# Phase 1 zeroing of the layer-1 accumulators, phase 3 gather index prefetch and gather/scatter interleave, and phase 4 pipeline depths

A Trainium2 kernel in raw Bass, reviewed for correctness before it was run.

## The reference

~~~python
import numpy as np
import jax
import jax.numpy as jnp
def _softmax(x, axis=-1):
    return jax.nn.softmax(x, axis=axis)
def _gelu(x):
    return jax.nn.gelu(x, approximate=True)
def _silu(x):
    return jax.nn.silu(x)
def _sigmoid(x):
    return jax.nn.sigmoid(x)
def _layernorm(x, axis=-1, eps=1e-05):
    m = jnp.mean(x, axis=axis, keepdims=True)
    v = jnp.var(x, axis=axis, keepdims=True)
    return (x - m) / jnp.sqrt(v + eps)
def _scatter_add(tgt, idx, src, axis=0):
    return tgt.at[idx].add(src)
def _segment_sum(src, seg, n):
    return jax.ops.segment_sum(src, seg, n)
kernel_name = 'mk_gnn_resnorm_d2_gnn_r64_40e1db'
def setup_inputs(seed: int=0):
    np.random.seed(seed)
    _w = jnp.asarray
    def _rec_inputs():
        import jax
        import jax.numpy as jnp
        _gk = jax.random.key(seed)
        x = -0.0009044 + 1 * jax.random.normal(jax.random.fold_in(_gk, 1), (100000, 32), jnp.float32)
        src = jax.random.randint(jax.random.fold_in(_gk, 2), (25000,), 0, 100000, jnp.int32)
        dst = jnp.minimum((100000 * jax.random.uniform(jax.random.fold_in(_gk, 3), (25000,)) ** 2.0).astype(jnp.int32), 99999)
        _o = jnp.argsort(dst, stable=True)
        src = src[_o]
        dst = dst[_o]
        edge_attr_3 = 0.000844983 + 0.999762 * jax.random.normal(jax.random.fold_in(_gk, 11), (25000, 3), jnp.float32)
        edge_weight = jax.random.uniform(jax.random.fold_in(_gk, 13), (25000,), jnp.float32, 0.0, 1)
        edge_weight1 = jax.random.uniform(jax.random.fold_in(_gk, 14), (25000, 1), jnp.float32, 0.0, 1)
        return (x, src, dst, edge_attr_3, edge_weight, edge_weight1)
    x, src, dst, edge_attr_3, edge_weight, edge_weight1 = _rec_inputs()
    def _L0_gnn_setup():
        import jax, jax.numpy as jnp
        import numpy as np
        N = 50000
        E = 25000
        D = 32
        H = 32
        key = jax.random.key(seed)
        ks = jax.random.split(key, 12)
        inputs = jax.random.normal(ks[0], (N, D), dtype=jnp.float32)
        e = jax.random.uniform(ks[1], (E, 1), dtype=jnp.float32)
        edge_index = jax.random.randint(ks[2], (2, E), 0, N, dtype=jnp.int64)
        s = 0.05
        W1 = jax.random.normal(ks[3], (3 * D, H), dtype=jnp.float32) * s
        b1 = jnp.zeros((H,), dtype=jnp.float32)
        W2 = jax.random.normal(ks[4], (H, H), dtype=jnp.float32) * s
        b2 = jnp.zeros((H,), dtype=jnp.float32)
        W3 = jax.random.normal(ks[5], (H, H), dtype=jnp.float32) * s
        b3 = jnp.zeros((H,), dtype=jnp.float32)
        W4 = jax.random.normal(ks[6], (H, H), dtype=jnp.float32) * s
        b4 = jnp.zeros((H,), dtype=jnp.float32)
        return {'inputs': inputs, 'e': e, 'edge_index': edge_index, 'W1': W1, 'b1': b1, 'W2': W2, 'b2': b2, 'W3': W3, 'b3': b3, 'W4': W4, 'b4': b4}
    _L0_gnn_all = _L0_gnn_setup()
    _L0_gnn_in = {k: v for k, v in _L0_gnn_all.items() if k in ('W1', 'b1', 'W2', 'b2', 'W3', 'b3', 'W4', 'b4')}
    del _L0_gnn_all
    def _L1_gnn_setup():
        import jax, jax.numpy as jnp
        import numpy as np
        from math import factorial, pi, sqrt
        MUL = 8
        RS = [(MUL, 0), (MUL, 1)]
        N_NODES = 20000
        N_EDGES = 10000
        FEAT_DIM = sum((m * (2 * l + 1) for m, l in RS))
        R_DIM = sum((mo * mi * (2 * min(lo, li) + 1) for mo, lo in RS for mi, li in RS))
        HIDDEN = 64
        def _cg(j1, j2, j3, m1, m2, m3):
            if m1 + m2 != m3:
                return 0.0
            f = factorial
            pre = sqrt((2 * j3 + 1) * f(j3 + j1 - j2) * f(j3 - j1 + j2) * f(j1 + j2 - j3) / f(j1 + j2 + j3 + 1))
            pre *= sqrt(f(j3 + m3) * f(j3 - m3) * f(j1 - m1) * f(j1 + m1) * f(j2 - m2) * f(j2 + m2))
            kmin = max(0, j2 - j3 - m1, j1 - j3 + m2)
            kmax = min(j1 + j2 - j3, j1 - m1, j2 + m2)
            s = 0.0
            for k in range(kmin, kmax + 1):
                s += (-1) ** k / (f(k) * f(j1 + j2 - j3 - k) * f(j1 - m1 - k) * f(j2 + m2 - k) * f(j3 - j2 + m1 + k) * f(j3 - j1 - m2 + k))
            return pre * s
        def _w3j_complex(l1, l2, l3):
            w = np.zeros((2 * l1 + 1, 2 * l2 + 1, 2 * l3 + 1))
            for m1 in range(-l1, l1 + 1):
                for m2 in range(-l2, l2 + 1):
                    m3 = -(m1 + m2)
                    if abs(m3) <= l3:
                        w[m1 + l1, m2 + l2, m3 + l3] = (-1) ** (l1 - l2 - m3) / sqrt(2 * l3 + 1) * _cg(l1, l2, l3, m1, m2, -m3)
            return w
        def _A(l):
            A = np.zeros((2 * l + 1, 2 * l + 1), dtype=complex)
            A[l, l] = 1.0
            for m in range(1, l + 1):
                A[l + m, l + m] = (-1) ** m / sqrt(2)
                A[l + m, l - m] = 1.0 / sqrt(2)
                A[l - m, l - m] = 1j / sqrt(2)
                A[l - m, l + m] = -1j * (-1) ** m / sqrt(2)
            return A
        def real_w3j(l1, l2, l3):
            wc = _w3j_complex(l1, l2, l3).astype(complex)
            wr = np.einsum('abc,ma,nb,oc->mno', wc, _A(l1).conj(), _A(l2).conj(), _A(l3).conj())
            i = int(np.argmax(np.abs(wr)))
            ph = wr.flat[i] / abs(wr.flat[i])
            wr = wr / ph
            assert np.abs(wr.imag).max() < 1e-10
            return np.real(wr).astype(np.float32)
        _W3J = {}
        for _mo, _lo in RS:
            for _mi, _li in RS:
                for _lf in range(abs(_lo - _li), _lo + _li + 1):
                    if (_lo, _lf, _li) not in _W3J:
                        _W3J[_lo, _lf, _li] = jnp.asarray(real_w3j(_lo, _lf, _li))
        _NORM = []
        for _mo, _lo in RS:
            _num = sum((mi * (2 * min(_lo, li) + 1) for mi, li in RS))
            _NORM.append(sqrt(4.0 * pi) * sqrt(2.0 * _lo + 1.0) / sqrt(_num))
        _F_OFFS = [0] + list(np.cumsum([mi * (2 * li + 1) for mi, li in RS]))
        def spherical_harmonics(rel_vec):
            r = rel_vec / jnp.linalg.norm(rel_vec, axis=-1, keepdims=True)
            x, y, z = (r[:, 0], r[:, 1], r[:, 2])
            y0 = jnp.full_like(x, 0.5 / sqrt(pi))[:, None]
            c1 = sqrt(3.0 / (4.0 * pi))
            y1 = c1 * jnp.stack([y, z, x], axis=-1)
            c2a = 0.5 * sqrt(15.0 / pi)
            c2b = 0.25 * sqrt(5.0 / pi)
            c2c = 0.25 * sqrt(15.0 / pi)
            y2 = jnp.stack([c2a * x * y, c2a * y * z, c2b * (3.0 * z * z - 1.0), c2a * x * z, c2c * (x * x - y * y)], axis=-1)
            return jnp.concatenate([y0, y1, y2], axis=-1)
        key = jax.random.key(seed)
        ks = jax.random.split(key, 6)
        features = jax.random.normal(ks[0], (N_NODES, FEAT_DIM), dtype=jnp.float32)
        abs_distances = jax.random.uniform(ks[1], (N_EDGES,), dtype=jnp.float32, minval=0.1, maxval=1.0)
        rel_vec = jax.random.normal(ks[2], (N_EDGES, 3), dtype=jnp.float32)
        edge_index = jax.random.randint(ks[3], (2, N_EDGES), 0, N_NODES, dtype=jnp.int32)
        w1 = jax.random.normal(ks[4], (1, HIDDEN), dtype=jnp.float32)
        b1 = jnp.zeros((HIDDEN,), jnp.float32)
        w2 = jax.random.normal(ks[5], (HIDDEN, R_DIM), dtype=jnp.float32) / sqrt(HIDDEN)
        b2 = jnp.zeros((R_DIM,), jnp.float32)
        return {'features': features, 'abs_distances': abs_distances, 'rel_vec': rel_vec, 'edge_index': edge_index, 'w1': w1, 'b1': b1, 'w2': w2, 'b2': b2}
    _L1_gnn_all = _L1_gnn_setup()
    _L1_gnn_in = {k: v for k, v in _L1_gnn_all.items() if k in ('w1', 'b1', 'w2', 'b2')}
    del _L1_gnn_all
    return {'x': x, 'src': src, 'dst': dst, 'edge_attr_3': edge_attr_3, 'edge_weight': edge_weight, 'edge_weight1': edge_weight1, 'L0_gnn_W1': _L0_gnn_in['W1'], 'L0_gnn_b1': _L0_gnn_in['b1'], 'L0_gnn_W2': _L0_gnn_in['W2'], 'L0_gnn_b2': _L0_gnn_in['b2'], 'L0_gnn_W3': _L0_gnn_in['W3'], 'L0_gnn_b3': _L0_gnn_in['b3'], 'L0_gnn_W4': _L0_gnn_in['W4'], 'L0_gnn_b4': _L0_gnn_in['b4'], 'L1_gnn_w1': _L1_gnn_in['w1'], 'L1_gnn_b1': _L1_gnn_in['b1'], 'L1_gnn_w2': _L1_gnn_in['w2'], 'L1_gnn_b2': _L1_gnn_in['b2']}
def reference(x, src, dst, edge_attr_3, edge_weight, edge_weight1, L0_gnn_W1, L0_gnn_b1, L0_gnn_W2, L0_gnn_b2, L0_gnn_W3, L0_gnn_b3, L0_gnn_W4, L0_gnn_b4, L1_gnn_w1, L1_gnn_b1, L1_gnn_w2, L1_gnn_b2):
    import jax
    import jax.numpy as jnp
    def _L0_gnn_ref(inputs, e, edge_index, W1, b1, W2, b2, W3, b3, W4, b4):
        import jax, jax.numpy as jnp
        import numpy as np
        N = 50000
        E = 25000
        D = 32
        H = 32
        x = inputs
        src = edge_index[0]
        dst = edge_index[1]
        ex1 = e * x[src]
        ex2 = e * x[dst]
        mi = jnp.zeros_like(x).at[dst].add(ex1)
        mo = jnp.zeros_like(x).at[src].add(ex2)
        h = jnp.concatenate([mi, mo, x], axis=1)
        h = jnp.tanh(h @ W1 + b1)
        h = jnp.tanh(h @ W2 + b2)
        h = jnp.tanh(h @ W3 + b3)
        return jnp.tanh(h @ W4 + b4)
    def _L1_gnn_ref(features, abs_distances, rel_vec, edge_index, w1, b1, w2, b2):
        import jax, jax.numpy as jnp
        import numpy as np
        from math import factorial, pi, sqrt
        MUL = 8
        RS = [(MUL, 0), (MUL, 1)]
        N_NODES = 20000
        N_EDGES = 10000
        FEAT_DIM = sum((m * (2 * l + 1) for m, l in RS))
        R_DIM = sum((mo * mi * (2 * min(lo, li) + 1) for mo, lo in RS for mi, li in RS))
        HIDDEN = 64
        def _cg(j1, j2, j3, m1, m2, m3):
            if m1 + m2 != m3:
                return 0.0
            f = factorial
            pre = sqrt((2 * j3 + 1) * f(j3 + j1 - j2) * f(j3 - j1 + j2) * f(j1 + j2 - j3) / f(j1 + j2 + j3 + 1))
            pre *= sqrt(f(j3 + m3) * f(j3 - m3) * f(j1 - m1) * f(j1 + m1) * f(j2 - m2) * f(j2 + m2))
            kmin = max(0, j2 - j3 - m1, j1 - j3 + m2)
            kmax = min(j1 + j2 - j3, j1 - m1, j2 + m2)
            s = 0.0
            for k in range(kmin, kmax + 1):
                s += (-1) ** k / (f(k) * f(j1 + j2 - j3 - k) * f(j1 - m1 - k) * f(j2 + m2 - k) * f(j3 - j2 + m1 + k) * f(j3 - j1 - m2 + k))
            return pre * s
        def _w3j_complex(l1, l2, l3):
            w = np.zeros((2 * l1 + 1, 2 * l2 + 1, 2 * l3 + 1))
            for m1 in range(-l1, l1 + 1):
                for m2 in range(-l2, l2 + 1):
                    m3 = -(m1 + m2)
                    if abs(m3) <= l3:
                        w[m1 + l1, m2 + l2, m3 + l3] = (-1) ** (l1 - l2 - m3) / sqrt(2 * l3 + 1) * _cg(l1, l2, l3, m1, m2, -m3)
            return w
        def _A(l):
            A = np.zeros((2 * l + 1, 2 * l + 1), dtype=complex)
            A[l, l] = 1.0
            for m in range(1, l + 1):
                A[l + m, l + m] = (-1) ** m / sqrt(2)
                A[l + m, l - m] = 1.0 / sqrt(2)
                A[l - m, l - m] = 1j / sqrt(2)
                A[l - m, l + m] = -1j * (-1) ** m / sqrt(2)
            return A
        def real_w3j(l1, l2, l3):
            wc = _w3j_complex(l1, l2, l3).astype(complex)
            wr = np.einsum('abc,ma,nb,oc->mno', wc, _A(l1).conj(), _A(l2).conj(), _A(l3).conj())
            i = int(np.argmax(np.abs(wr)))
            ph = wr.flat[i] / abs(wr.flat[i])
            wr = wr / ph
            assert np.abs(wr.imag).max() < 1e-10
            return np.real(wr).astype(np.float32)
        _W3J = {}
        for _mo, _lo in RS:
            for _mi, _li in RS:
                for _lf in range(abs(_lo - _li), _lo + _li + 1):
                    if (_lo, _lf, _li) not in _W3J:
                        _W3J[_lo, _lf, _li] = jnp.asarray(real_w3j(_lo, _lf, _li))
        _NORM = []
        for _mo, _lo in RS:
            _num = sum((mi * (2 * min(_lo, li) + 1) for mi, li in RS))
            _NORM.append(sqrt(4.0 * pi) * sqrt(2.0 * _lo + 1.0) / sqrt(_num))
        _F_OFFS = [0] + list(np.cumsum([mi * (2 * li + 1) for mi, li in RS]))
        def spherical_harmonics(rel_vec):
            r = rel_vec / jnp.linalg.norm(rel_vec, axis=-1, keepdims=True)
            x, y, z = (r[:, 0], r[:, 1], r[:, 2])
            y0 = jnp.full_like(x, 0.5 / sqrt(pi))[:, None]
            c1 = sqrt(3.0 / (4.0 * pi))
            y1 = c1 * jnp.stack([y, z, x], axis=-1)
            c2a = 0.5 * sqrt(15.0 / pi)
            c2b = 0.25 * sqrt(5.0 / pi)
            c2c = 0.25 * sqrt(15.0 / pi)
            y2 = jnp.stack([c2a * x * y, c2a * y * z, c2b * (3.0 * z * z - 1.0), c2a * x * z, c2c * (x * x - y * y)], axis=-1)
            return jnp.concatenate([y0, y1, y2], axis=-1)
        src, dst = (edge_index[0], edge_index[1])
        R = jax.nn.relu(abs_distances[:, None] @ w1 + b1) @ w2 + b2
        Y = spherical_harmonics(rel_vec)
        Fj = features[src]
        E = Fj.shape[0]
        msg_blocks = []
        r_off = 0
        for i, (mo, lo) in enumerate(RS):
            acc = jnp.zeros((E, mo, 2 * lo + 1), dtype=features.dtype)
            for j, (mi, li) in enumerate(RS):
                n_lf = 2 * min(lo, li) + 1
                sz = mo * mi * n_lf
                Rb = R[:, r_off:r_off + sz].reshape(E, mo, mi, n_lf)
                r_off += sz
                Fb = Fj[:, _F_OFFS[j]:_F_OFFS[j + 1]].reshape(E, mi, 2 * li + 1)
                for k, lf in enumerate(range(abs(lo - li), lo + li + 1)):
                    C = _W3J[lo, lf, li]
                    Yf = Y[:, lf * lf:(lf + 1) * (lf + 1)]
                    acc = acc + _NORM[i] * jnp.einsum('euv,ef,evi,ofi->euo', Rb[..., k], Yf, Fb, C)
            msg_blocks.append(acc.reshape(E, -1))
        msg = jnp.concatenate(msg_blocks, axis=-1)
        out = jnp.zeros((features.shape[0], msg.shape[1]), dtype=features.dtype)
        out = out.at[dst].add(msg)
        return out
    edge_index = jnp.stack([src, dst])
    x = _layernorm(x + _L0_gnn_ref(x, edge_weight1, edge_index, L0_gnn_W1, L0_gnn_b1, L0_gnn_W2, L0_gnn_b2, L0_gnn_W3, L0_gnn_b3, L0_gnn_W4, L0_gnn_b4), axis=-1)
    x = _layernorm(x + _L1_gnn_ref(x, edge_weight, edge_attr_3, edge_index, L1_gnn_w1, L1_gnn_b1, L1_gnn_w2, L1_gnn_b2), axis=-1)
    return x
_drawn_inputs = setup_inputs
def setup_inputs(seed=0):
    import zlib
    import numpy as np
    out = dict(_drawn_inputs(seed))
    spreads = {'L0_gnn_b1': (0.0, 0.8),
     'L0_gnn_b2': (0.0, 0.8),
     'L0_gnn_b3': (0.0, 0.339),
     'L0_gnn_b4': (0.0, 0.1),
     'L1_gnn_b1': (0.0, 0.289),
     'L1_gnn_b2': (0.0, 0.1)}
    factors = {'edge_weight1': 8.0, 'L0_gnn_W1': 8.0, 'L0_gnn_W2': 8.0, 'L0_gnn_W3': 6.836}
    for name, (base, spread) in spreads.items():
        noise = np.random.default_rng([zlib.crc32(name.encode()), seed]).standard_normal(out[name].shape)
        drawn = base * np.exp(spread * noise) if base else spread * noise
        out[name] = jnp.asarray(drawn.astype(out[name].dtype))
    for name, factor in factors.items():
        out[name] = (out[name] * factor).astype(out[name].dtype)
    return out
~~~

## The kernel before

This version passed the check below.

Parts that the change does not touch are left out, as marked.

~~~python
from contextlib import ExitStack
from math import sqrt
import concourse.bass as bass
from concourse import mybir
F32 = mybir.dt.float32
I32 = mybir.dt.int32
ALU = mybir.AluOpType
ACT = mybir.ActivationFunctionType
AX_X = mybir.AxisListType.X
P = 128
N, E, D = 100000, 25000, 32
J = 4
WIN = P * J
NW = -(-N // WIN)
NPAD = NW * WIN
NT = -(-E // P)
U = 7
NG = NT // U
HALF = NT // 2
BW = 4
NB = NW // BW
BC = BW * P
PAD_NODE = N + P
EPS = 1e-5
HID, RC = 64, 384
assert NT == NW and NG * U == NT and NG % 2 == 0 and NB * BW == NW and NB % 2 == 1
assert PAD_NODE + NT * P - E <= NPAD
C_00 = 0.25
C_10 = sqrt(3.0 / 32.0)
C_11_0 = sqrt(1.0 / 32.0)
C_11_1 = sqrt(3.0 / 64.0)
C_11_2 = 0.375
def count(g, per, off=0):
    i, k = g
    return i * (2 * per) + (k * per + off)
def slot_count(g, per):
    i, k = g
    return i * per + (k // 2 + 1) * per
def wait(eng, sem, value):
    if isinstance(value, int) and value <= 0:
        return
    eng.wait_ge(sem, value)
def over_pairs(eng, step, n):
# ... lines 44 to 48 left out
    if n % 2:
        step((n // 2 - 1, 2))
def staged(eng, stages, n):
    lag = len(stages)
    def step(s, ends=False):
        for k in reversed(range(lag)):
            if stages[k] and (not ends or 0 <= s[1] - k < n):
                stages[k]((s[0], s[1] - k))
    peeled = lag + 1 + (lag + 1) % 2
# ... lines 58 to 84 left out
def gnn_kernel(nc, x, src, dst, ea, ew, ew1, W1, b1, W2, b2, W3, b3, W4, b4, rw1, rb1, rw2, rb2, out):
    x_w = x.rearrange("(w p j) f -> p w (j f)", p=P, j=J)
    out_w = out.rearrange("(w p j) f -> p w (j f)", p=P, j=J)
    def dram(name):
        return nc.dram_tensor(name, (NPAD, D), F32, kind="Internal").ap()
    def windows(a):
        return a.rearrange("(w p j) f -> p w (j f)", p=P, j=J)
    acc_in, acc_out, xc_d, x1_d = dram("acc_in"), dram("acc_out"), dram("xc_d"), dram("x1_d")
    acc_l1 = [dram("acc_l1a"), dram("acc_l1b")]
    with ExitStack() as ctx:
        def sb(name, shape, dt=F32):
            return ctx.enter_context(nc.sbuf_tensor(name, shape, dt))
        phase_1, phase_2 = ExitStack(), ExitStack()
        def sb1(name, shape, dt=F32):
            return phase_1.enter_context(nc.sbuf_tensor(name, shape, dt))
        def sb2(name, shape, dt=F32):
            return phase_2.enter_context(nc.sbuf_tensor(name, shape, dt))
        def sem(name):
            return ctx.enter_context(nc.semaphore(name))
        def pair(make, name, *a):
            return [make(f"{name}{h}", *a) for h in range(2)]
        res = sb("res", [P, NW, P])
        ident = sb("ident", [P, P])
        lower = sb("lower", [P, P])
        zeros = sb("zeros", [P, 512])
        tr_i = sb("tr_i", [P, 1], I32)
        tr_f = sb("tr_f", [P, 1])
        key_f = sb("key_f", [P, 2, NT])
        key_i = sb("key_i", [P, 2, NT + U], I32)
        to_spare = sb("to_spare", [P, 2, NT])
        w1e = sb("w1e", [P, NT])
        dir5 = sb("dir5", [P, NT, 5])
        sdst_all = sb("sdst_all", [P, NT + U], I32)
        w1ab = sb("w1ab", [2 * D, D])
        w1c = sb("w1c", [P, P])
        wl = [sb(f"wl{n}", [P, P]) for n in range(3)]
        centre = sb("centre", [P, P])
        centred = sb("centred", [P, P])
        bias = sb("bias", [P, 4])
        rw1c = sb("rw1c", [HID, 2])
        rw_raw = sb("rw_raw", [HID + 1, RC])
        rw = sb("rw", [HID + 1, 24, 16])
        rw_t = sb("rw_t", [HID + 1, 8, 8])
        rows_d = pair(sb, "rows_d", [P, U, P], I32)
        gidx = pair(sb, "gidx", [P, 2, U], I32)
        sidx = pair(sb, "sidx", [P, 2, U], I32)
        gat = pair(sb, "gat", [P, 2, U, D])
        same = sb("same", [P, 2, U, P])
        idx_rows = sb1("idx_rows", [HALF, 2, 2, P], I32)
        val_rows = sb1("val_rows", [HALF, 6, 2, P])
        ea_rows = sb1("ea_rows", [HALF, 2, P * 3])
# ... lines 136 to 139 left out
        rinv = sb1("rinv", [P, NT])
        rows_s = pair(sb1, "rows_s", [P, U, P], I32)
        wmsg = sb1("wmsg", [P, 2, U, D])
        earlier = sb1("earlier", [P, 2, U, P])
# ... lines 144 to 160 left out
        rstd = sb("rstd", [P, BW * J])
        var = sb("var", [P, NB, BW * J])
        dev = sb("dev", [P, NB, BW * J])
        rsd = sb("rsd", [P, NB, BW * J])
        newton = pair(sb, "newton", [P, BW * J])
        hid = [pair(sb2, f"hid{n}_", [P, BC]) for n in range(4)]
# ... lines 167 to 181 left out
        psum = [ctx.enter_context(nc.psum_tensor(f"bank{n}", [P, 512], F32)) for n in range(8)]
# ... lines 183 to 265 left out
        def batch(b):
            return res[:, bass.ds(count(b, BW), BW), :]
        def rows(b):
            return batch(b).rearrange("p w (j f) -> p (w j) f", f=D)
        def small(a, b):
            return a[:, bass.ds(count(b, 1), 1), :].rearrange("p o n -> p (o n)")
        def landed_3(g, c, more=0):
            i, k = g
            in_pair = [(h + t) % 2 for h in range(k % 2 + 1) for t in range(U)].count(c)
            return i * (16 * U) + 16 * ((k // 2) * U + in_pair + more)
        N_WLD = 16 * (8 * J + 5)
        @block.sync
        def _(sp):
# ... lines 279 to 282 left out
            sp.dma_start(ea_rows[:, :, :], half(ea)).then_inc(s_eld, 16)
            sp.wait_ge(s_fill, 6)
            def load_1(g):
                h = g[1] % 2
                t0 = count(g, U)
                wait(sp, a_same, count(g, 2, -2))
                for rows, a in ((rows_s[h], src), (rows_d[h], dst)):
                    sp.dma_start(rows[:, :, :], a[bass.ds(t0, U), :].partition_broadcast(P)).then_inc(a_rows[h], 16)
                wait(sp, a_xt_p, count(g, 1, -1))
                wait(sp, a_xcen, count(g, 1, -1))
                sp.dma_start(xw[h][:, :, :], x_w[:, bass.ds(t0, U), :]).then_inc(a_xw[h], 16)
            sp.wait_ge(s_eld, 64)
            sp.sem_inc(s_first, 1)
            load_1((0, 0))
            for n, wt in enumerate((W1[2 * D:3 * D, :], W2, W3, W4)):
                for j in range(J):
                    s = slice(D * j, D * j + D)
                    sp.dma_start((w1c, *wl)[n][s, s], wt).then_inc(s_wld, 16)
            for n, b in enumerate((b1, b2, b3, b4)):
                for j in range(J):
                    sp.dma_start(bias[D * j:D * j + D, n:n + 1], b).then_inc(s_wld, 16)
            sp.dma_start(w1ab[:, :], W1[0:2 * D, :]).then_inc(s_wld, 16)
            sp.dma_start(rw1c[:, 0:1], rw1).then_inc(s_wld, 16)
            sp.dma_start(rw1c[:, 1:2], rb1).then_inc(s_wld, 16)
            sp.dma_start(rw_raw[0:HID, :], rw2).then_inc(s_wld, 16)
            sp.dma_start(rw_raw[HID:HID + 1, :], rb2).then_inc(s_wld, 16)
            def store_1(g):
                h = g[1] % 2
                sp.wait_ge(a_xcen, count(g, 1, 1))
                sp.dma_start(windows(xc_d)[:, bass.ds(count(g, U), U), :], xcen[h][:, :, :]).then_inc(a_xst[h], 16)
            def step_1(g):
                load_1((g[0], g[1] + 1))
                store_1(g)
            step_1((0, 0))
            with sp.Fori(0, NG // 2 - 1) as i:
                step_1((i, 1))
                step_1((i, 2))
            store_1((0, NG - 1))
            for a in acc_l1:
                sp.dma_start(a.rearrange("(p a c) f -> p a (c f)", p=P, c=16),
                             zeros[:, :].unsqueeze(1).broadcast_to([P, NPAD // P // 16, 512])).then_inc(s_zero1, 16)
            for h in range(2):
                sp.wait_ge(a_xst[h], 16 * NG // 2)
            for s in a_sc:
                sp.wait_ge(s, 16 * NT)
            def load_2(b):
                h = b[1] % 2
                ws = bass.ds(count(b, BW), BW)
                wait(sp, m_pre, count(b, 1, -1))
                for buf, a in ((ld_a[h], acc_in), (ld_b[h], acc_out)):
                    sp.dma_start(buf[:, :].rearrange("p (w c) -> p w c", w=BW), windows(a)[:, ws, :]).then_inc(m_ld[h], 16)
            def load_xc_2(b):
                h = b[1] % 2
                ws = bass.ds(count(b, BW), BW)
                wait(sp, m_y, count(b, 1, -1))
                sp.dma_start(ld_c[h][:, :].rearrange("p (w c) -> p w c", w=BW), windows(xc_d)[:, ws, :]).then_inc(m_xc[h], 16)
            def store_2(b):
                ws = bass.ds(count(b, BW), BW)
                sp.wait_ge(m_x1, count(b, 1, 1))
                sp.dma_start(windows(x1_d)[:, ws, :], res[:, ws, :]).then_inc(m_st, 16)
            staged(sp, [load_2, None, None, None, None, load_xc_2] + [None] * 4 + [store_2], NB)
            def load_3(g):
                h = g[1] % 2
                t0 = count(g, U)
                wait(sp, c_same, count(g, 1, -1))
                sp.dma_start(rows_d[h][:, :, :], dst[bass.ds(t0, U), :].partition_broadcast(P)).then_inc(c_rows[h], 16)
                wait(sp, c_ht, count(g, 1, -1))
                sp.dma_start(arow[h][:, :].rearrange("p (t q) -> p t q", t=U),
                             ew[bass.ds(t0, U), :].partition_broadcast(HID)).then_inc(c_arow[h], 16)
            over_pairs(sp, load_3, NG)
            for s in c_sc:
                sp.wait_ge(s, 16 * NT // 2)
            def load_4(b):
                h = b[1] % 2
                wait(sp, z_sum, count(b, 1, -1))
                for buf, a in ((ld_a[h], acc_l1[0]), (ld_b[h], acc_l1[1])):
                    sp.dma_start(buf[:, :].rearrange("p (w c) -> p w c", w=BW),
                                 windows(a)[:, bass.ds(count(b, BW), BW), :]).then_inc(z_ld[h], 16)
            def store_4(b):
                h = b[1] % 2
                sp.wait_ge(z_out, count(b, 1, 1))
                sp.dma_start(out_w[:, bass.ds(count(b, BW), BW), :],
                             ysq[h][:, :].rearrange("p (w c) -> p w c", w=BW)).then_inc(z_st[h], 16)
            staged(sp, [load_4] + [None] * 5 + [store_4], NB)
            sp.wait_ge(z_st[0], 16 * (NB // 2 + 1))
            sp.wait_ge(z_st[1], 16 * (NB // 2))
        @block.gpsimd
        def _(pool):
            pool.memset(ident[:, :], 0.0).then_inc(s_const, 1)
            pool.memset(lower[:, :], 1.0).then_inc(s_const, 1)
            pool.iota(tr_i[:, :], [[0, 1]], base=N, channel_multiplier=1).then_inc(s_const, 1)
            pool.wait_ge(s_const, 3)
            pool.affine_select(out=ident[:, :], in_=ident[:, :], compare_op=ALU.not_equal, fill=1.0, base=0,
                               pattern=[[-1, P]], channel_multiplier=1).then_inc(s_const, 1)
            pool.affine_select(out=lower[:, :], in_=lower[:, :], compare_op=ALU.is_gt, fill=0.0, base=0,
                               pattern=[[-1, P]], channel_multiplier=1).then_inc(s_const, 1)
            def gather(h, c, k, table, sem_):
                pool.indirect_dma_start(gat[h][:, c, k, :], None, table,
                                        bass.IndirectOffsetOnAxis(ap=gidx[h][:, c, k:k + 1], axis=0)).then_inc(sem_, 16)
            def scatter_1(g, c, k):
                h = g[1] % 2
                wait_here(pool, a_sc[c], count(g, 16 * U, 16 * k), s_passed)
                pool.indirect_dma_start((acc_in, acc_out)[c], bass.IndirectOffsetOnAxis(ap=sidx[h][:, 1 - c, k:k + 1], axis=0),
                                        pay[h][:, c, k, :], None, compute_op=ALU.add).then_inc(a_sc[c], 16)
            def ready_1(g):
                wait_here(pool, a_pay, count(g, 1, 1), s_passed)
                wait_here(pool, a_sidx, count(g, 1, 1), s_passed)
            def step_1(g, first=False):
                h = g[1] % 2
                before = (g[0], g[1] - 2)
                wait_here(pool, a_idx, count(g, 1, 1), s_passed)
                wait_here(pool, a_wmsg, count(g, 1, -1), s_passed)
                for k in range(U):
                    gather(h, 0, k, x, a_gat[h])
                    if not first:
                        if k == 0:
                            ready_1(before)
                        scatter_1(before, 0, k)
                    gather(h, 1, k, x, a_gat[h])
                    if not first:
                        scatter_1(before, 1, k)
            step_1((0, 0), first=True)
            step_1((0, 1), first=True)
            pool.wait_ge(s_zero, 32)
            step_1((0, 2))
            step_1((0, 3))
            with pool.Fori(0, NG // 2 - 2) as i:
                step_1((i, 4))
                step_1((i, 5))
            for g in (NG - 2, NG - 1):
                ready_1((0, g))
                for k in range(U):
                    scatter_1((0, g), 0, k)
                    scatter_1((0, g), 1, k)
            for s in a_sc:
                pool.wait_ge(s, 16 * NT)
            pool.wait_ge(a_xw1, 2 * NG)
            def step_2(b):
                h = b[1] % 2
                pool.wait_ge(m_ld[h], slot_count(b, 32))
                wait(pool, m_mm[0], count(b, 1, -1))
                pool.tensor_tensor(ld_a[h][:, :], ld_a[h][:, :], ld_b[h][:, :], ALU.add).then_inc(m_sum1, 1)
                pool.wait_ge(m_sum1, count(b, 1, 1))
                pool.tensor_tensor(pre[h][:, :].rearrange("p (w c) -> p w c", w=BW), ld_a[h][:, :].rearrange("p (w c) -> p w c", w=BW),
                                   res[:, bass.ds(count(b, BW), BW), :], ALU.add).then_inc(m_pre, 1)
            over_pairs(pool, step_2, NB)
            def scatter_3(g, k):
                h = g[1] % 2
                c = (h + k) % 2
                earlier_3 = [(h + a) % 2 for a in range(k)].count(c)
                wait_here(pool, c_sc[c], landed_3((g[0], g[1] - 1), c, earlier_3), s_passed)
                pool.indirect_dma_start(acc_l1[c], bass.IndirectOffsetOnAxis(ap=sidx[h][:, 0, k:k + 1], axis=0),
                                        pay1[h][:, k, :], None, compute_op=ALU.add).then_inc(c_sc[c], 16)
            def step_3(g, first=False):
                h = g[1] % 2
                before = (g[0], g[1] - 2)
                wait_here(pool, c_gidx, count(g, 1, 1), s_passed)
                wait_here(pool, c_fk, count(g, 1, -1), s_passed)
                for k in range(U):
                    gather(h, 0, k, x1_d, c_gat[h])
                    if not first:
                        if k == 0:
                            wait_here(pool, c_pay, count(before, 1, 1), s_passed)
                            wait_here(pool, c_sidx, count(before, 1, 1), s_passed)
                        scatter_3(before, k)
            pool.wait_ge(m_st, 16 * NB)
            pool.wait_ge(s_zero1, 32)
            step_3((0, 0), first=True)
            step_3((0, 1), first=True)
            step_3((0, 2))
            step_3((0, 3))
            with pool.Fori(0, NG // 2 - 2) as i:
                step_3((i, 4))
                step_3((i, 5))
            pool.wait_ge(c_pay, NG)
            pool.wait_ge(c_sidx, NG)
            for g in (NG - 2, NG - 1):
                for k in range(U):
                    scatter_3((0, g), k)
            for s in c_sc:
                pool.wait_ge(s, 16 * NT // 2)
            def add_4(b):
                h = b[1] % 2
                pool.wait_ge(z_ld[h], slot_count(b, 32))
                wait(pool, z_y, count(b, 1, -1))
                pool.tensor_tensor(pre[h][:, :], ld_a[h][:, :], ld_b[h][:, :], ALU.add).then_inc(z_sum, 1)
            def norm_4(b):
                h = b[1] % 2
                pool.wait_ge(z_r, count(b, 1, 1))
                wait(pool, z_st[h], slot_count(b, 16) - 16)
                pool.tensor_tensor(nodes(ysq[h][:, :]), rows(b), small(rsd, b).unsqueeze(2).broadcast_to([P, BW * J, D]),
                                   ALU.mult).then_inc(z_out, 1)
            staged(pool, [add_4, None, None, None, norm_4], NB)
        @block.scalar
        def _(act):
            def clear(accs, done):
                for a in accs:
                    act.dma_start(a.rearrange("(p a c) f -> p a (c f)", p=P, c=16),
                                  zeros[:, :].unsqueeze(1).broadcast_to([P, NPAD // P // 16, 512])).then_inc(done, 16)
            act.wait_ge(s_fill, 1)
            act.wait_ge(s_first, 1)
            clear((acc_in, acc_out), s_zero)
            act.wait_ge(s_sum, 1)
            act.activation(rnorm[:, :], rsum[:, :], ACT.Sqrt).then_inc(s_norm, 1)
            act.wait_ge(s_wld, N_WLD)
            def step_1(g):
                h = g[1] % 2
                act.wait_ge(a_xt_p, count(g, 1, 1))
                wait(act, a_xw1_p, count(g, 1))
                act_copy(act, xt[:, 0:4, :], psum[0][:, :]).then_inc(a_xt, 1)
                act_copy(act, xt[:, 4:U, :], psum[1][:, 0:3 * P]).then_inc(a_xt, 1)
# ... lines 494 to 498 left out
                w0 = count(g, U)
                act_copy(act, res[:, bass.ds(w0, 4), :], psum[4][:, :].rearrange("p (w c) -> p w c", w=4)).then_inc(a_xw1, 1)
                act_copy(act, res[:, bass.ds(w0 + 4, 3), :], psum[5][:, 0:3 * P].rearrange("p (w c) -> p w c", w=3)).then_inc(a_xw1, 1)
                act.wait_ge(a_pay_p, count(g, 1, 1))
                for s in a_sc:
                    wait(act, s, count(g, 16 * U, -16 * U))
                act_copy(act, pay[h][:, 0], psum[6][:, 0:U * D].rearrange("p (t f) -> p t f", t=U))
                act_copy(act, pay[h][:, 1], psum[7][:, 0:U * D].rearrange("p (t f) -> p t f", t=U)).then_inc(a_pay, 1)
            over_pairs(act, step_1, NG)
            def tanh(n, b):
                h = b[1] % 2
# ... lines 510 to 512 left out
            def square_2(b):
# ... lines 514 to 516 left out
                act.activation(wins(ysq[h][:, :]), batch(b), ACT.Square, scale=D ** -0.5).then_inc(m_sq, 1)
            staged(act, [lambda b, n=n: tanh(n, b) for n in range(4)] + [None, square_2], NB)
            def hidden_3(g):
                h = g[1] % 2
                act.wait_ge(c_arow[h], slot_count(g, 16))
                wait(act, c_r, count(g, U, -U))
                act.activation(ht[h][0:HID, :], arow[h][:, :], ACT.Relu, bias=rw1c[:, 1:2], scale=rw1c[:, 0:1]).then_inc(c_ht, 1)
            def features_3(g):
                h = g[1] % 2
                act.wait_ge(c_gat[h], slot_count(g, 16 * U))
                wait(act, c_fk, count(g, 1))
                vec = gat[h][:, 0, :, 8:32].rearrange("p t (v i) -> p t v i", i=3)
# ... lines 529 to 535 left out
            def copy_3(g):
# ... lines 537 to 540 left out
                act_copy(act, pay1[h][:, :, :], psum[7][:, 0:U * D].rearrange("p (t f) -> p t f", t=U)).then_inc(c_pay, 1)
            def step_3(g, first=False):
                hidden_3(g)
                if not first:
# ... lines 545 to 562 left out
        def _(pe):
# ... lines 564 to 572 left out
            def step_1(g):
                h = g[1] % 2
                pe.wait_ge(a_xw[h], slot_count(g, 16))
                wait(pe, a_xt, count(g, 2))
                for k in range(U):
# ... lines 578 to 599 left out
            over_pairs(pe, step_1, NG)
            pe.wait_ge(a_xw1, 2 * NG)
            pe.wait_ge(a_pay, NG)
            pe.wait_ge(a_msg, 2 * NG)
            def turn(b):
                h = b[1] % 2
# ... lines 606 to 615 left out
            def back(b):
# ... lines 617 to 622 left out
                ins.then_inc(m_mm[4], 1)
            staged(pe, [turn] + [lambda b, n=n: layer(n, b) for n in range(1, 4)] + [back], NB)
            pe.wait_ge(s_wprep, 1)
            for s in m_act:
                pe.wait_ge(s, NB)
            pe.wait_ge(m_y, NB)
            pe.wait_ge(c_ones, 2)
            def radial(g, k):
# ... lines 631 to 636 left out
            def sum_3(g):
# ... lines 638 to 643 left out
                ins.then_inc(c_pay_p, 1)
            def step_3(g, first=False):
                for k in range(U):
                    radial(g, k)
                    if k == 2 and not first:
                        sum_3((g[0], g[1] - 1))
            step_3((0, 0), first=True)
            step_3((0, 1))
            with pe.Fori(0, NG // 2 - 1) as i:
                step_3((i, 2))
                step_3((i, 3))
            sum_3((0, NG - 1))
        @block.vector
        def _(dve):
            dve.memset(zeros[:, :], 0.0).then_inc(s_fill, 1)
            for t in (w1c, *wl):
                dve.memset(t[:, :], 0.0).then_inc(s_fill, 1)
            dve.memset(centre[:, :], 0.0).then_inc(s_fill, 1)
            dve.memset(key_i[:, :, NT:NT + U], 0).then_inc(s_fill, 1)
            dve.memset(sdst_all[:, NT:NT + U], 0).then_inc(s_fill, 1)
            dve.wait_ge(s_fill, 8)
            for j in range(J):
                s = slice(D * j, D * j + D)
                dve.memset(centre[s, s], -1.0 / D).then_inc(s_fill, 1)
            dve.wait_ge(s_fill, 12)
            dve.wait_ge(s_const, 5)
            dve.tensor_tensor(centred[:, :], centre[:, :], ident[:, :], ALU.add).then_inc(s_fill, 1)
            dve.wait_ge(s_fill, 13)
            dve.tensor_copy(centre[:, :], centred[:, :]).then_inc(s_fill, 1)
            dve.tensor_copy(tr_f[:, :], tr_i[:, :]).then_inc(s_fill, 1)
            dve.wait_ge(s_eld, 64)
            dve.tensor_copy(val_rows[:, 0:2], idx_rows[:, :, :, :])
            e3 = ea_rows[:, :, :].rearrange("r c (q i) -> r c q i", i=3)
            for n, i in enumerate((1, 2, 0)):
                ins = dve.tensor_copy(val_rows[:, 3 + n], e3[:, :, :, i])
            ins.then_inc(s_erow, 1)
            dve.wait_ge(s_ecol, 1)
# ... lines 681 to 683 left out
            prep.mark(dve.tensor_copy(key_f[:, :, :], keys))
            prep.mark(dve.tensor_copy(key_i[:, :, 0:NT], keys))
            dve.wait_ge(s_fill, 15)
            prep.mark(dve.tensor_scalar(to_spare[:, :, :], keys, -1.0, tr_f[:, :], ALU.mult, ALU.add))
            prep.mark(dve.tensor_copy(w1e[:, :], psum[1][:, 0:NT]))
# ... lines 689 to 696 left out
            prep.need()
            prep.mark(dve.tensor_tensor(dir5[:, :, 0:3], rel[:, :, :], rinv[:, :].unsqueeze(2).broadcast_to([P, NT, 3]), ALU.mult))
            prep.need()
            prep.mark(dve.tensor_copy(dir5[:, :, 3:5], dir5[:, :, 0:2]))
            prep.end()
            prep.need()
            dve.tensor_copy(gidx[0][:, :, :], key_i[:, :, 0:U]).then_inc(a_idx, 1)
            dve.wait_ge(a_idx, 1)
            dve.memset(row_f[:, :, :], 0.0).then_inc(s_ready, 1)
            ch = Chain(dve, a_dve, 6)
            def step_1(g):
                h = g[1] % 2
                t0 = count(g, U)
                ts = bass.ds(t0, U)
                ch.begin(g)
                dve.wait_ge(a_rows[h], slot_count(g, 32))
                wait(dve, a_msg_p, count(g, 1))
                for c, rows in enumerate((rows_s[h], rows_d[h])):
                    dve.tensor_tensor(same[:, c], rows[:, :, :], key_f[:, c, ts].unsqueeze(2).broadcast_to([P, U, P]),
                                      ALU.is_equal).then_inc(a_same, 1)
                dve.wait_ge(a_same, count(g, 2, 2))
                for c in range(2):
                    ch.mark(dve.tensor_tensor(earlier[:, c], same[:, c], lower[:, :].unsqueeze(1).broadcast_to([P, U, P]), ALU.mult))
                ch.need()
                ch.mark(dve.tensor_reduce(dups[:, :, :], earlier[:, :, :, :], AX_X, ALU.add))
# ... lines 722 to 726 left out
                ch.need()
                wait(dve, a_gat[1 - h], slot_count((g[0], g[1] - 1), 32 * U))
                dve.tensor_copy(gidx[1 - h][:, :, :], key_i[:, :, bass.ds(t0 + U, U)]).then_inc(a_idx, 1)
                dve.wait_ge(a_xw[h], slot_count(g, 16))
                xn = xw[h][:, :, :].rearrange("p w (j f) -> p (w j) f", f=D)
                ch.mark(dve.tensor_reduce(xmean[:, :], xn, AX_X, ALU.add))
                ch.need()
                wait(dve, a_xst[h], slot_count(g, 16) - 16)
                dve.scalar_tensor_tensor(out=xcen[h][:, :, :].rearrange("p w (j f) -> p (w j) f", f=D),
                                         in0=xmean[:, :].unsqueeze(2).broadcast_to([P, U * J, D]), scalar=-1.0 / D, in1=xn,
                                         op0=ALU.mult, op1=ALU.add).then_inc(a_xcen, 1)
                dve.wait_ge(a_gat[h], slot_count(g, 32 * U))
                dve.tensor_tensor(wmsg[:, :, :, :], gat[h][:, :, :, :],
                                  w1e[:, ts].unsqueeze(1).unsqueeze(3).broadcast_to([P, 2, U, D]), ALU.mult
                                  ).then_inc(a_wmsg, 1)
                for s in a_sc:
# ... lines 743 to 745 left out
                ch.end()
            over_pairs(dve, step_1, NG)
            dve.wait_ge(s_wld, N_WLD)
            b = [rw_raw[:, 64 * n:64 * n + 64].rearrange("p (u v) -> p u v", v=8) for n in range(3)]
            b11 = rw_raw[:, 192:384].rearrange("p (u v k) -> p u v k", v=8, k=3)
            dve.tensor_scalar(rw[:, 0:8, 0:8], b[0], C_00, None, ALU.mult)
            dve.tensor_scalar(rw[:, 0:8, 8:16], b[1], C_00, None, ALU.mult)
            dve.tensor_scalar(rw[:, 8:16, 0:8], b[2], C_10, None, ALU.mult)
            dve.tensor_scalar(rw[:, 8:16, 8:16], b11[:, :, :, 2], C_11_2, None, ALU.mult)
            dve.tensor_scalar(rw[:, 16:24, 8:16], b11[:, :, :, 1], C_11_1, None, ALU.mult)
            dve.tensor_scalar(rw_t[:, :, :], b11[:, :, :, 2], -C_11_2 / 3.0, None, ALU.mult).then_inc(s_wchain, 1)
            dve.wait_ge(s_wchain, 1)
            dve.scalar_tensor_tensor(out=rw[:, 16:24, 0:8], in0=b11[:, :, :, 0], scalar=C_11_0, in1=rw_t[:, :, :],
                                     op0=ALU.mult, op1=ALU.add).then_inc(s_wprep, 1)
            def add_2(b):
                h = b[1] % 2
                dve.wait_ge(m_mm[4], count(b, 1, 1))
                dve.wait_ge(m_xc[h], slot_count(b, 16))
                dve.tensor_tensor(batch(b), wins(psum[4][:, :]), wins(ld_c[h][:, :]), ALU.add).then_inc(m_y, 1)
            mch = Chain(dve, m_dve, 11)
            def root_2(b):
# ... lines 767 to 770 left out
                dve.wait_ge(m_ssq, count(b, 1, 1))
                v, y, t = vps[:, :], newton[0], newton[1]
                mch.mark(dve.tensor_scalar(v, ssq[:, :], EPS, None, ALU.add))
                mch.need()
                mch.mark(dve.tensor_scalar(y[:, :].bitcast(I32), v.bitcast(I32), -0.5, float(0x5f3759df), ALU.mult, ALU.add))
                for _ in range(3):
                    mch.need()
                    mch.mark(dve.tensor_tensor(t[:, :], y[:, :], y[:, :], ALU.mult))
                    mch.need()
                    mch.mark(dve.scalar_tensor_tensor(out=t[:, :], in0=t[:, :], scalar=-0.5, in1=v, op0=ALU.mult, op1=ALU.mult))
                    mch.need()
                    mch.mark(dve.scalar_tensor_tensor(out=y[:, :], in0=t[:, :], scalar=1.5, in1=y[:, :], op0=ALU.add, op1=ALU.mult))
                mch.need()
                dve.tensor_tensor(rows(b), rows(b), y[:, :].unsqueeze(2).broadcast_to([P, BW * J, D]), ALU.mult).then_inc(m_x1, 1)
                mch.end()
            staged(dve, [add_2, None, root_2], NB)
            for h in range(2):
                dve.memset(ht[h][HID:HID + 1, :], 1.0).then_inc(c_ones, 1)
            dve.tensor_copy(gidx[0][:, 0, :], key_i[:, 0, 0:U]).then_inc(c_gidx, 1)
            cch = Chain(dve, c_dve, 2)
            def reduce_3(g, k):
                q = k % 2
                dve.wait_ge(c_use, count(g, U, k + 1))
                dve.tensor_reduce(red_s[:, k, :], prod_s[q][:, :, :], AX_X, ALU.add)
                dve.tensor_reduce(red_v[:, k, :, :], prod_v[q][:, :, :, :], AX_X, ALU.add).then_inc(c_red, 1)
            def step_3(g):
                h = g[1] % 2
                t0 = count(g, U)
                ts = bass.ds(t0, U)
                cch.begin(g)
                wait(dve, c_gat[1 - h], slot_count((g[0], g[1] - 1), 16 * U))
                dve.tensor_copy(gidx[1 - h][:, 0, :], key_i[:, 0, bass.ds(t0 + U, U)]).then_inc(c_gidx, 1)
                dve.wait_ge(c_rows[h], slot_count(g, 16))
                wait(dve, c_pay_p, count(g, 1, -1))
                dve.tensor_tensor(same[:, h], rows_d[h][:, :, :], key_f[:, 1, ts].unsqueeze(2).broadcast_to([P, U, P]),
                                  ALU.is_equal).then_inc(c_same, 1)
                dve.wait_ge(c_feat, count(g, 1, 1))
                def along(a):
                    return dir5[:, ts, a:a + 3].unsqueeze(2).broadcast_to([P, U, 8, 3])
                dve.tensor_tensor(dprod[:, :, :, :], feat5[:, :, :, 0:3], along(0), ALU.mult)
                dve.tensor_tensor(kp[:, 0], feat5[:, :, :, 2:5], along(1), ALU.mult)
                cch.mark(dve.tensor_tensor(kp[:, 1], feat5[:, :, :, 1:4], along(2), ALU.mult))
                cch.need()
                dve.tensor_reduce(fd[h][:, :, 1, :], dprod[:, :, :, :], AX_X, ALU.add)
                dve.tensor_tensor(fk[h][:, :, :, 1, :].rearrange("p t i v -> p t v i"), kp[:, 0], kp[:, 1],
                                  ALU.subtract).then_inc(c_fk, 1)
                dve.wait_ge(c_fk, count(g, 1, 1))
                for k in range(U):
                    q = k % 2
                    dve.wait_ge(c_r, count(g, U, k + 1))
                    wait(dve, c_red, count(g, U, max(k - 1, 0)))
                    r_s = psum[k][:, 0:256].rearrange("p (u v) -> p u v", v=16)
                    r_v = psum[k][:, 256:384].rearrange("p (u v) -> p u v", v=16)
                    dve.tensor_tensor(prod_s[q][:, :, :], r_s, fd[h][:, k].rearrange("p a v -> p (a v)").unsqueeze(1).broadcast_to([P, 16, 16]),
                                      ALU.mult)
                    dve.tensor_tensor(prod_v[q][:, :, :, :], r_v.unsqueeze(2).broadcast_to([P, 8, 3, 16]),
                                      fk[h][:, k].rearrange("p i a v -> p i (a v)").unsqueeze(1).broadcast_to([P, 8, 3, 16]),
                                      ALU.mult).then_inc(c_use, 1)
                    if k >= 1:
                        reduce_3(g, k - 1)
                reduce_3(g, U - 1)
                dve.wait_ge(c_red, count(g, U, U))
                cch.mark(dve.tensor_tensor(rq[:, :, :, :], red_s[:, :, 8:16].unsqueeze(3).broadcast_to([P, U, 8, 3]), along(0), ALU.mult))
                cch.need()
                dve.tensor_copy(msg1[h][:, :, 0:8], red_s[:, :, 0:8])
# ... lines 836 to 840 left out
                cch.end()
            over_pairs(dve, step_3, NG)
            zch = Chain(dve, z_dve, 2)
            def add_4(b):
                h = b[1] % 2
                zch.begin(b)
# ... lines 847 to 850 left out
                zch.need()
                dve.scalar_tensor_tensor(out=rows(b), in0=ssq[:, :].unsqueeze(2).broadcast_to([P, BW * J, D]),
                                         scalar=-1.0 / D, in1=nodes(pre[h][:, :]), op0=ALU.mult, op1=ALU.add).then_inc(z_y, 1)
                zch.end()
            def var_4(b):
# ... lines 856 to 859 left out
                dve.wait_ge(z_n, count(b, 1, 1))
                dve.tensor_scalar(small(var, b), rstd[:, :], EPS, None, ALU.add).then_inc(z_var, 1)
            def inverse_4(b):
                dve.wait_ge(z_root, count(b, 1, 1))
                dve.reciprocal(small(rsd, b), small(dev, b)).then_inc(z_r, 1)
            staged(dve, [add_4, None, var_4, None, inverse_4], NB)
_INS = ["x", "src", "dst", "edge_attr_3", "edge_weight", "edge_weight1",
        "L0_gnn_W1", "L0_gnn_b1", "L0_gnn_W2", "L0_gnn_b2", "L0_gnn_W3", "L0_gnn_b3", "L0_gnn_W4", "L0_gnn_b4",
        "L1_gnn_w1", "L1_gnn_b1", "L1_gnn_w2", "L1_gnn_b2"]
def kernel(**inputs):
# ... lines 870 to 888 left out
    for n in _INS:
        v = np.ascontiguousarray(a[n])
        arrays[f"in_{n}"] = v
        args.append(nc.dram_tensor(f"in_{n}", v.shape, mybir.dt.from_np(v.dtype), kind="ExternalInput").ap())
    out = nc.dram_tensor("out", (NPAD, D), F32, kind="ExternalOutput").ap()
# ... lines 894 to 897 left out
~~~

## The change

The change removes stalls from three places. The zeroing of `acc_l1` is cut into per-group DMAs that run beside phase 1, instead of two large DMAs at its end. In phase 3 the gather indices are prepared two groups ahead and each step's scatters trail its gathers by `AHEAD` tiles, so Pool starts gathers before it has to wait for payloads. In phase 4 the normalise and store stages move two batches later, so Pool and SP do not sit waiting for the inverse deviation.

~~~diff
--- before.py
+++ after.py
@@ -21,8 +21,9 @@
 NB = NW // BW
 BC = BW * P
 PAD_NODE = N + P
 EPS = 1e-5
+AHEAD = 4
 HID, RC = 64, 384
 assert NT == NW and NG * U == NT and NG % 2 == 0 and NB * BW == NW and NB % 2 == 1
 assert PAD_NODE + NT * P - E <= NPAD
 C_00 = 0.25
@@ -109,9 +110,9 @@
         zeros = sb("zeros", [P, 512])
         tr_i = sb("tr_i", [P, 1], I32)
         tr_f = sb("tr_f", [P, 1])
         key_f = sb("key_f", [P, 2, NT])
-        key_i = sb("key_i", [P, 2, NT + U], I32)
+        key_i = sb("key_i", [P, 2, NT + 2 * U], I32)
         to_spare = sb("to_spare", [P, 2, NT])
         w1e = sb("w1e", [P, NT])
         dir5 = sb("dir5", [P, NT, 5])
         sdst_all = sb("sdst_all", [P, NT + U], I32)
@@ -309,19 +310,22 @@
             def store_1(g):
                 h = g[1] % 2
                 sp.wait_ge(a_xcen, count(g, 1, 1))
                 sp.dma_start(windows(xc_d)[:, bass.ds(count(g, U), U), :], xcen[h][:, :, :]).then_inc(a_xst[h], 16)
+            def clear_1(g):
+                for a in acc_l1:
+                    sp.dma_start(windows(a)[:, bass.ds(count(g, U), U), :],
+                                 zeros[:, 0:P].unsqueeze(1).broadcast_to([P, U, P])).then_inc(s_zero1, 16)
             def step_1(g):
                 load_1((g[0], g[1] + 1))
                 store_1(g)
+                clear_1(g)
             step_1((0, 0))
             with sp.Fori(0, NG // 2 - 1) as i:
                 step_1((i, 1))
                 step_1((i, 2))
             store_1((0, NG - 1))
-            for a in acc_l1:
-                sp.dma_start(a.rearrange("(p a c) f -> p a (c f)", p=P, c=16),
-                             zeros[:, :].unsqueeze(1).broadcast_to([P, NPAD // P // 16, 512])).then_inc(s_zero1, 16)
+            clear_1((0, NG - 1))
             for h in range(2):
                 sp.wait_ge(a_xst[h], 16 * NG // 2)
             for s in a_sc:
                 sp.wait_ge(s, 16 * NT)
@@ -362,9 +366,9 @@
                 h = b[1] % 2
                 sp.wait_ge(z_out, count(b, 1, 1))
                 sp.dma_start(out_w[:, bass.ds(count(b, BW), BW), :],
                              ysq[h][:, :].rearrange("p (w c) -> p w c", w=BW)).then_inc(z_st[h], 16)
-            staged(sp, [load_4] + [None] * 5 + [store_4], NB)
+            staged(sp, [load_4] + [None] * 7 + [store_4], NB)
             sp.wait_ge(z_st[0], 16 * (NB // 2 + 1))
             sp.wait_ge(z_st[1], 16 * (NB // 2))
         @block.gpsimd
         def _(pool):
@@ -437,17 +441,18 @@
                 h = g[1] % 2
                 before = (g[0], g[1] - 2)
                 wait_here(pool, c_gidx, count(g, 1, 1), s_passed)
                 wait_here(pool, c_fk, count(g, 1, -1), s_passed)
-                for k in range(U):
-                    gather(h, 0, k, x1_d, c_gat[h])
-                    if not first:
-                        if k == 0:
+                for k in range(U + AHEAD):
+                    if k < U:
+                        gather(h, 0, k, x1_d, c_gat[h])
+                    if not first and k >= AHEAD:
+                        if k == AHEAD:
                             wait_here(pool, c_pay, count(before, 1, 1), s_passed)
                             wait_here(pool, c_sidx, count(before, 1, 1), s_passed)
-                        scatter_3(before, k)
+                        scatter_3(before, k - AHEAD)
             pool.wait_ge(m_st, 16 * NB)
-            pool.wait_ge(s_zero1, 32)
+            pool.wait_ge(s_zero1, 16 * 2 * NG)
             step_3((0, 0), first=True)
             step_3((0, 1), first=True)
             step_3((0, 2))
             step_3((0, 3))
@@ -471,9 +476,9 @@
                 pool.wait_ge(z_r, count(b, 1, 1))
                 wait(pool, z_st[h], slot_count(b, 16) - 16)
                 pool.tensor_tensor(nodes(ysq[h][:, :]), rows(b), small(rsd, b).unsqueeze(2).broadcast_to([P, BW * J, D]),
                                    ALU.mult).then_inc(z_out, 1)
-            staged(pool, [add_4, None, None, None, norm_4], NB)
+            staged(pool, [add_4] + [None] * 5 + [norm_4], NB)
         @block.scalar
         def _(act):
             def clear(accs, done):
                 for a in accs:
@@ -658,9 +663,9 @@
             dve.memset(zeros[:, :], 0.0).then_inc(s_fill, 1)
             for t in (w1c, *wl):
                 dve.memset(t[:, :], 0.0).then_inc(s_fill, 1)
             dve.memset(centre[:, :], 0.0).then_inc(s_fill, 1)
-            dve.memset(key_i[:, :, NT:NT + U], 0).then_inc(s_fill, 1)
+            dve.memset(key_i[:, :, NT:NT + 2 * U], 0).then_inc(s_fill, 1)
             dve.memset(sdst_all[:, NT:NT + U], 0).then_inc(s_fill, 1)
             dve.wait_ge(s_fill, 8)
             for j in range(J):
                 s = slice(D * j, D * j + D)
@@ -785,9 +790,10 @@
                 mch.end()
             staged(dve, [add_2, None, root_2], NB)
             for h in range(2):
                 dve.memset(ht[h][HID:HID + 1, :], 1.0).then_inc(c_ones, 1)
-            dve.tensor_copy(gidx[0][:, 0, :], key_i[:, 0, 0:U]).then_inc(c_gidx, 1)
+            for h in range(2):
+                dve.tensor_copy(gidx[h][:, 0, :], key_i[:, 0, U * h:U * h + U]).then_inc(c_gidx, 1)
             cch = Chain(dve, c_dve, 2)
             def reduce_3(g, k):
                 q = k % 2
                 dve.wait_ge(c_use, count(g, U, k + 1))
@@ -797,15 +803,14 @@
                 h = g[1] % 2
                 t0 = count(g, U)
                 ts = bass.ds(t0, U)
                 cch.begin(g)
-                wait(dve, c_gat[1 - h], slot_count((g[0], g[1] - 1), 16 * U))
-                dve.tensor_copy(gidx[1 - h][:, 0, :], key_i[:, 0, bass.ds(t0 + U, U)]).then_inc(c_gidx, 1)
                 dve.wait_ge(c_rows[h], slot_count(g, 16))
                 wait(dve, c_pay_p, count(g, 1, -1))
                 dve.tensor_tensor(same[:, h], rows_d[h][:, :, :], key_f[:, 1, ts].unsqueeze(2).broadcast_to([P, U, P]),
                                   ALU.is_equal).then_inc(c_same, 1)
                 dve.wait_ge(c_feat, count(g, 1, 1))
+                dve.tensor_copy(gidx[h][:, 0, :], key_i[:, 0, bass.ds(t0 + 2 * U, U)]).then_inc(c_gidx, 1)
                 def along(a):
                     return dir5[:, ts, a:a + 3].unsqueeze(2).broadcast_to([P, U, 8, 3])
                 dve.tensor_tensor(dprod[:, :, :, :], feat5[:, :, :, 0:3], along(0), ALU.mult)
                 dve.tensor_tensor(kp[:, 0], feat5[:, :, :, 2:5], along(1), ALU.mult)
~~~

## The check

The check is the build for the chip, then a run in the instruction-level simulator with its race detector on. The run must end, and the outputs must be finite and agree with the reference within bounds. The ways it can end:

A. it passes
B. a data race: two accesses to the same memory (SBUF, PSUM or DRAM) that nothing orders, a PSUM bank conflict among them
C. a semaphore race: a wait that different increments can meet, or an increment or clear that is not ordered with a wait and can change what the wait sees
D. deadlock or hang: instructions wait on each other for ever, whether the build finds the cycle, the simulator stops, or the run times out
E. NaN or inf turns up in an output or on the way
F. wrong values: finite, but they differ from the reference by more than the check allows
G. a read of memory that was never written or still holds another tile's data, or an access out of bounds
H. the build refuses the kernel: no space, an operand or instruction that the hardware rules do not allow, or a check of the builder such as low-precision accumulation
I. the chip stops the program with an error

## The review, before the run

Sizes: NT = NW = 196, U = 7, NG = 28, NB = 49.

**`gidx` reuse (least trusted).** The wait on `c_gat[1 - h]` is gone. Step g now overwrites `gidx[h]`, which group g's own gathers read. The order comes from `dve.wait_ge(c_feat, count(g, 1, 1))` just above the copy. ScalarE's `features_3` first waits `c_gat[h]` for `slot_count(g, 16 * U)`, so all seven gathers have landed. The increment of `c_feat` is in a hidden line. It must follow the reads of `gat`, because VectorE has no other wait on ScalarE before it uses `feat5`, `fd` and `fk`.

**`c_gidx` counts.** Two initial copies give 2, and step g raises the count to g+3. Pool's group g needs g+1, which step g-2 supplies. Groups 0 and 1 are covered by the initial copies. The initial write of `gidx[1]` follows phase 1's last gather, since step 27 waited on `a_gat[1]` there.

**`key_i` bounds.** The last slice starts at 189 + 14 = 203 and ends at 210 = NT + 2U. The memset covers 196 to 210. The tail is copied but never gathered with. The extra SBUF is 56 bytes per partition.

**`gat` reuse.** Gathers now start earlier and up to five precede the `c_pay` wait. The explicit guard `c_fk >= g-1` still stands before the first gather. It implies `c_feat` for g-2, so ScalarE's reads of that slot are over. It also keeps group g from adding to `c_gat[h]` before the wait for g-2 has passed.

**Gather/scatter loop.** `range(U + AHEAD)` is 0..10. Gathers run for k = 0..6 and scatters for k-4 = 0..6, seven of each. The first scatter follows the waits on `c_pay` and `c_sidx`. Scatter order is unchanged, so the `landed_3` values still match and each accumulator's scatters stay serial. The last two groups are drained after the loop as before.

**Phase 3 cycles.** Group g's gathers need `c_gidx` and `c_fk` from VectorE step g-2, and their later part needs `c_pay` of g-2. None depends on group g. The old code already waited for that payload after its first gather, so the new order asks for nothing earlier.

**Clearing `acc_l1`.** `clear_1` runs for group 0, for 13 × 2 loop groups and for group 27: 28 calls, 56 DMAs, 896 increments. Pool waits `16 * 2 * NG` = 896 before any scatter, and only the full total can meet that. Windows 0..195 are covered once. Source and destination are both [128, 7, 128]. `zeros` is ready through `sp.wait_ge(s_fill, 6)` and is not a phase buffer. SP reads `acc_l1` only after the final `c_sc` waits.

**Phase 4 Pool.** `norm_4` now has lag 6. Pool reaches `norm_4(b)` after `add_4(b+5)`, which needs `z_y >= b+4`, so VectorE's `add_4(b+3)`. `inverse_4(b)` comes first in VectorE's step b+4 and needs nothing later from Pool.

**Phase 4 SP.** `store_4(b)` follows `load_4(b+7)`, which needs `add_4(b+5)`; Pool runs that before `norm_4(b)`. `norm_4(b+2)` waits for store b, which needs only Pool steps up to b+6. No cycle closes.

**Phase 4 buffers.** `rows(b)` and `rsd` have a place per batch, so the later read is safe. `ysq[h]` is guarded by `z_st[h]` before the write and by `z_out` before the store. The hidden ScalarE code in phase 4 is unchanged and its semaphores count batches, not lags.

**Pipeline peeling.** Stage lists grow from 5 to 7 and from 7 to 9, giving peels of 8 and 10. Both stay even, and since each trip takes two batches, batch parity still selects the right half. The earliest looped batch of the last stage is index 2 in each. Final waits on `z_st` are 16 × 25 and 16 × 24, which is 49 stores.

**Numerics.** Arithmetic and accumulation order are the same. Zeroing covers the whole padded array.

Chances: A 0.91, B 0.03, C 0.01, D 0.02, E 0.005, F 0.01, G 0.005, H 0.01, I 0.00.

Forecast: A

## The result

The version passed the check.

## Which parts matter

Each of these was run through the same check:

- the change without its part at lines 662 to 789 (from `dve.memset(key_i[:, :, NT:NT + U], 0).then_inc(s_fill, 1)`) of the kernel before: read memory that it had not written, or went out of bounds ("RuntimeError: Attempt to read data for sbuf tensor key_i (id: 13) accessed memory that's uninitialized")
- the change without its part at lines 801 to 808 (from `wait(dve, c_gat[1 - h], slot_count((g[0], g[1] - 1), 16 * U))`) of the kernel before: failed with a data race ("RaceCondition: Single-core race (core 0) / WRITE(gidx1) without proper synchronization with prior op WRITE(gidx1) which is DVE instruction #1093, but this WRITE is only synchronized with DVE instructions through #1088. / Prior Instruction I-3427 : DVE TensorCopy out=[dt.int32@gidx1_set:[[14, 128], [1, 7]]] in=[dt.int32@key_i_set+7:[[420, 128], [1, 7]]]  update:S[c_gidx]++1")

## Why

**The index copy in phase 3.** Step g used to fill the other slot, `gidx[1 - h]`. It now fills `gidx[h]`, the slot that group g's own gathers read. The order comes from the line above the copy, `dve.wait_ge(c_feat, count(g, 1, 1))`. ScalarE's `features_3` first takes `act.wait_ge(c_gat[h], slot_count(g, 16 * U))`, so all seven gathers of the group have landed. The `c_feat` increment is in a part left out, but VectorE's reads of `feat5` rest on the same wait.

The same chain orders write after write. An initial copy raises `c_gidx`, Pool waits for that count, gathers, and the landed gathers lead to `c_feat`.

The second run shows what happens without this. The two initial copies stay, and step 0 still writes `gidx[1 - h]` at its top. Its wait is `slot_count((0, -1), 112)` = 0, and `wait` skips a value of 0. The copy therefore meets the initial copy of `gidx[1]`, whose input is printed as `key_i_set+7`, with nothing between them. The detector reports a race between two VectorE writes. Being on one engine in program order did not satisfy it.

**The counts of `c_gidx`.** Two initial copies give 2, and step g raises the count to g+3. Pool's group g waits for g+1, which step g-2 supplies. Groups 0 and 1 rest on the initial copies.

**The tail of `key_i`.** Reading two groups ahead means step 27 starts at 27·7 + 14 = 203 and ends at 210. The tensor is now 196 + 14 = 210 wide, and the memset covers 196 to 210. The first run kept the old memset, which stops at 203, and the old single initial copy. It stopped on an uninitialised read of `key_i`, which fits the last slice, although no gather uses those values. That run does not separate the memset from the second initial copy. With the copy alone missing, group 1 would gather through indices that phase 1 left in `gidx[1]`, a wrong-value risk that was not run.

**Gathers ahead of scatters.** `range(U + AHEAD)` gives 11 trips: gathers at k = 0..6 and scatters at k-4 = 0..6. Reuse of `gat` still rests on `wait_here(pool, c_fk, count(g, 1, -1), s_passed)` before the first gather. Scatter order is unchanged, so `landed_3` still counts correctly. The waits on `c_pay` and `c_sidx` still come before the first scatter. Had the condition stayed `k == 0` inside the `k >= AHEAD` branch, no trip would have waited for the payload (not run).

**Zeroing `acc_l1`.** `clear_1` runs 1 + 26 + 1 = 28 times with two DMAs each, so `s_zero1` reaches 56·16 = 896 = `16 * 2 * NG`. Many of these DMAs may be in flight on one semaphore. The Trainium skill's page "DMA: Bandwidth & Descriptors" says intermediate values then do not show which data has landed, and Pool waits for the full total. Leaving 32 there would count only a small share of the zeroing's increments (not run).

**Phase 4 depths.** `norm_4(b)` comes after Pool's `add_4(b+5)`, which waits for VectorE's `add_4(b+3)`. VectorE's `inverse_4(b)` comes next, so in the printed code it needs nothing that Pool does from `norm_4(b)` on. `store_4(b)` comes after `load_4(b+7)`, which needs `add_4(b+5)`, and Pool runs that before `norm_4(b)`. `ysq[h]` stays guarded by `z_st[h]` and `z_out`.

**Not settled.** No run leaves out the zeroing, the `AHEAD` loop or the phase 4 depths. Those rest on the code and on the one passing run. The `sidx` and `pay1` guards are in parts left out.

## On a chip

The pass does not show that the change is faster. `clear_1` writes runs of 512 bytes where the old DMAs wrote 2 KiB, and the Trainium skill's page "DMA: Bandwidth & Descriptors" gives 512 bytes as the least for line rate, so the cost of these DMAs beside phase 1's traffic is open. This rests on that page and on the access patterns in the code.

## The review in hindsight

The forecast was right. The deciding step was `gidx` reuse: it noticed that step g now overwrites the slot its own group reads, and closed this through `c_feat` and `c_gat[h]`. The `key_i` arithmetic, "ends at 210 = NT + 2U", matches what the first left-out run tripped over.

There is one small gap. The review ordered the new copy only against the gathers' reads and the initial `gidx[1]` copy only against phase 1. It did not spell out the write-after-write order between an initial copy and the step copy to the same slot, which is the pair the second run reports. The chain it named covers that pair, since the gathers wait on `c_gidx`, so the conclusion stands.

## What to carry to other kernels

When a prefetch goes one group deeper, recheck together the width of the source, the filled tail, the initial fills and the wait that guards each slot; the two runs above failed when these were only partly changed. When two VectorE writes hit the same bytes, look for a wait chain between them: in the second run the race detector did not accept program order. A padded slice must be written even if its values are copied and never used.
